# A change to a kernel

A Trainium2 kernel in Tile. Each change is traced through the code before it is run; then its result is given, and at the end why.

## The inputs

From the reference program:

~~~python
kernel_name = 'mk_xattn_ffn_d2_seqx_r4_8e1316'
~~~

The reference program's inputs, by name, type and shape:

~~~text
x: float32 [16, 112, 256]
ctx_1024: float32 [16, 375, 256]
mask_1x1xSxS2_ff0: float32 [1, 1, 112, 375]
mask_BxS_bk1: bool [16, 112]
L0_xattn_wq: float32 [256, 256]
L0_xattn_wk: float32 [256, 256]
L0_xattn_wv: float32 [256, 256]
L0_xattn_wo: float32 [256, 256]
L0_ffn_wr: float32 [8, 256]
L0_ffn_w1: float32 [8, 256, 1024]
L0_ffn_b1: float32 [8, 1024]
L0_ffn_w2: float32 [8, 1024, 256]
L0_ffn_b2: float32 [8, 256]
L1_ffn_gate_w: float32 [256, 8]
L1_ffn_w1: float32 [8, 256, 1024]
L1_ffn_w2: float32 [8, 1024, 256]
L1_ffn_w3: float32 [8, 256, 1024]
~~~

## The kernel

This version passes the check below.

~~~python
from contextlib import ExitStack
import concourse.bass as bass
import concourse.tile as tile
from concourse import mybir
from concourse.masks import make_identity
from concourse._compat import with_exitstack
F32 = mybir.dt.float32
I32 = mybir.dt.int32
U32 = mybir.dt.uint32
U8 = mybir.dt.uint8
AF = mybir.ActivationFunctionType
ALU = mybir.AluOpType
AX = mybir.AxisListType
PSUM = bass.MemoryType.PSUM
DRAM = bass.MemoryType.DRAM
B, S, S2, D = 16, 112, 375, 256
H, HD = 16, 16
E, F = 8, 1024
KC = D // 128
FC = F // 128
NK, KT = 3, 125
T = B * S
TOP_K = 2
CAP = max(8, int(max(1, T * TOP_K // E) * 1.25))
NJ = CAP // S
ROWS = E * CAP
G = 4
EPS = 1e-5
NEG_BIG = 1.0e9
BIG = 3.0e38
JITTER2 = 0.02
assert CAP == NJ * S and S2 == NK * KT
@with_exitstack
def xattn_ffn_kernel(ctx: ExitStack, tc: tile.TileContext, a: dict, out: bass.AP):
    nc = tc.nc
    const = ctx.enter_context(tc.tile_pool(name="const", bufs=1))
    dram = ctx.enter_context(tc.tile_pool(name="dram", bufs=1, space=DRAM))
    wpool = ctx.enter_context(tc.tile_pool(name="wpool", bufs=3))
    small = ctx.enter_context(tc.tile_pool(name="small", bufs=2))
    ident = const.tile([128, 128], F32, name="ident")
    make_identity(nc, ident)
    ones = const.tile([S, S], F32, name="ones")
    nc.gpsimd.memset(ones, 1.0)
    before = const.tile([S, S], F32, name="before")
    nc.gpsimd.affine_select(
        out=before, in_=ones, pattern=[[1, S]], compare_op=ALU.is_gt, fill=0.0, base=0, channel_multiplier=-1
    )
    iota8 = const.tile([S, E], F32, name="iota8")
    nc.gpsimd.iota(iota8, pattern=[[1, E]], base=0, channel_multiplier=0, allow_small_or_imprecise_dtypes=True)
    spare = const.tile([S, 1], F32, name="spare")
    nc.gpsimd.iota(spare, pattern=[[0, 1]], base=ROWS, channel_multiplier=1, allow_small_or_imprecise_dtypes=True)
    eps = const.tile([128, 1], F32, name="eps")
    nc.gpsimd.memset(eps, EPS)
    zeros = const.tile([128, D], F32, name="zeros")
    nc.gpsimd.memset(zeros, 0.0)
    xg = dram.tile([ROWS + S, D], F32, name="xg")
    yg = dram.tile([ROWS + S, D], F32, name="yg")
    x = const.tile([S, B, D], F32, name="x")
    nc.sync.dma_start(out=x, in_=a["x"].rearrange("b s d -> s b d"))
    gates = const.tile([S, B, TOP_K], F32, name="gates")
    dest = const.tile([S, B, TOP_K], I32, name="dest")
    macc = const.tile([S, B + 1, E], F32, name="macc")
    nc.gpsimd.memset(macc[:, 0, :], 0.0)
    bias1 = const.tile([S, B], F32, name="bias1")
    wrT = const.tile([128, KC, E], F32, name="wrT")
    gw = const.tile([128, KC, E], F32, name="gw")
    b1T = const.tile([128, E, FC], F32, name="b1T")
    w_te = const.tile([S, B, E], F32, name="w_te")
    mv4 = const.tile([S, B, 2], F32, name="mv4")
    def w_in(src, e, name):
        t = wpool.tile([128, KC, F], F32, tag="w", name=f"{name}_{e}")
        nc.sync.dma_start(out=t, in_=src[e].rearrange("(k p) f -> p k f", p=128))
        return t
    def w_out(src, e, name, pool=wpool):
        t = pool.tile([128, FC, D], F32, tag="w", name=f"{name}_{e}")
        nc.sync.dma_start(out=t, in_=src[e].rearrange("(k p) d -> p k d", p=128))
        return t
    def stats(mv, j, xt):
        st = small.tile([S, 6], F32, tag="st", name="st")
        nc.vector.bn_stats(out=st, in_=xt)
        nc.vector.bn_aggr(out=mv[:, j, :], in_=st)
    def rstd_of(mv, n):
        r = small.tile([S, n], F32, tag=f"rstd{n}", name="rstd")
        nc.scalar.activation(r, mv[:, :, 1], AF.Sqrt, bias=eps[:S])
        nc.vector.reciprocal(r, r)
        return r
    def normed(pool, mv, rstd, j, xt, tag, bufs=2):
        xn = pool.tile([S, D], F32, tag=tag, name=tag, bufs=bufs)
        nc.vector.tensor_scalar(xn, xt, mv[:, j, 0:1], rstd[:, j : j + 1], ALU.subtract, ALU.mult)
        return xn
    def transposed(psum, tag, dst, src):
        ps = psum.tile([128, KC, S], F32, tag=tag, name="ps_t")
        for k in range(KC):
            nc.tensor.transpose(ps[:, k, :], src[:, k * 128 : (k + 1) * 128], ident[:S, :S])
        nc.scalar.copy(dst, ps)
    def top2(lg):
        srt = small.tile([S, G, 8], F32, tag="srt", name="srt")
        ind = small.tile([S, G, 8], U32, tag="ind", name="ind")
        for j in range(G):
            nc.vector.max(srt[:, j, :], lg[:, j, :])
            nc.vector.max_index(ind[:, j, :], srt[:, j, :], lg[:, j, :])
        num = small.tile([S, G, TOP_K], F32, tag="num", name="num")
        nc.vector.tensor_copy(num, ind[:, :, 0:TOP_K])
        oh = small.tile([S, G, TOP_K, E], F32, tag="oh", name="oh")
        full = [S, G, TOP_K, E]
        nc.vector.tensor_tensor(
            oh,
            iota8.unsqueeze(1).unsqueeze(1).to_broadcast(full),
            num.unsqueeze(3).to_broadcast(full),
            ALU.is_equal,
        )
        return srt, num, oh
    cstack = ExitStack()
    cpool = cstack.enter_context(tc.tile_pool(name="cpool", bufs=1))
    c_nat = [cpool.tile([KT, NK, D], F32, name=f"c_{b}") for b in range(B)]
    c_T = [cpool.tile([128, KC, S2], F32, name=f"cT_{b}") for b in range(B)]
    with tc.tile_pool(name="aw", bufs=1) as aw, tc.tile_pool(name="ap", bufs=2) as ap, tc.tile_pool(
        name="ps_sc", bufs=4, space=PSUM
    ) as ps_sc, tc.tile_pool(name="ps_t", bufs=2, space=PSUM) as ps_t, tc.tile_pool(
        name="ps_a", bufs=1, space=PSUM
    ) as ps_a:
        wq = aw.tile([128, KC, D], F32, name="wq")
        wk = aw.tile([128, KC, D], F32, name="wk")
        wv = aw.tile([128, KC, D], F32, name="wv")
        wo = aw.tile([128, KC, D], F32, name="wo")
        nmask = aw.tile([S, S2], F32, name="nmask")
        mrow = aw.tile([B, S], U8, name="mrow")
        wr_nat = aw.tile([E, D], F32, name="wr_nat")
        b1_nat = aw.tile([E * FC, 128], F32, name="b1_nat")
        def load_c(b):
            nc.sync.dma_start(out=c_nat[b], in_=a["ctx_1024"][b].rearrange("(c p) d -> p c d", p=KT))
        for t, n in ((wq, "wq"), (wk, "wk")):
            nc.scalar.dma_start(out=t, in_=a[f"L0_xattn_{n}"].rearrange("(k p) f -> p k f", p=128))
        load_c(0)
        for t, n in ((wv, "wv"), (wo, "wo")):
            nc.scalar.dma_start(out=t, in_=a[f"L0_xattn_{n}"].rearrange("(k p) f -> p k f", p=128))
        nc.sync.dma_start(out=nmask, in_=a["mask_1x1xSxS2_ff0"][0, 0])
        load_c(1)
        nc.sync.dma_start(out=mrow, in_=a["mask_BxS_bk1"])
        nc.sync.dma_start(out=wr_nat, in_=a["L0_ffn_wr"])
        nc.sync.dma_start(out=gw, in_=a["L1_ffn_gate_w"].rearrange("(k p) e -> p k e", p=128))
        nc.sync.dma_start(out=b1_nat, in_=a["L0_ffn_b1"].rearrange("e (k p) -> (e k) p", p=128))
        for b in range(2, B):
            load_c(b)
        nc.sync.dma_start(
            out=xg[0:ROWS, :].rearrange("(p r) d -> p r d", p=128),
            in_=zeros.unsqueeze(1).to_broadcast([128, ROWS // 128, D]),
        )
        nc.sync.dma_start(out=yg[ROWS : ROWS + S, :], in_=zeros[:S, :])
        w1_next, w2_next = w_in(a["L0_ffn_w1"], 0, "w1"), w_out(a["L0_ffn_w2"], 0, "w2")
        wqp = aw.tile([128, KC, 2, D], F32, name="wqp")
        nc.gpsimd.memset(wqp, 0.0)
        for k in range(KC):
            for p in range(2):
                nc.gpsimd.tensor_copy(
                    wqp[:, k, p, :].rearrange("q (h two d) -> q h two d", two=2, d=HD)[:, :, p, :],
                    wq[:, k, :].rearrange("q (h two d) -> q h two d", two=2, d=HD)[:, :, p, :],
                )
        nc.vector.tensor_scalar(nmask, nmask, -1.0, None, ALU.mult)
        mv1 = aw.tile([S, B, 2], F32, name="mv1")
        for b in range(B):
            stats(mv1, b, x[:, b, :])
        rstd1 = aw.tile([S, B], F32, name="rstd1")
        nc.scalar.activation(rstd1, mv1[:, :, 1], AF.Sqrt, bias=eps[:S])
        nc.vector.reciprocal(rstd1, rstd1)
        mrow_f = aw.tile([B, S], F32, name="mrow_f")
        nc.vector.tensor_copy(mrow_f, mrow)
        psm = ps_t.tile([128, 512], F32, tag="t", name="psm")
        nc.tensor.transpose(psm[:S, :B], mrow_f, ident[:B, :B])
        nc.vector.tensor_scalar(bias1, psm[:S, :B], NEG_BIG, -NEG_BIG, ALU.mult, ALU.add)
        psr = ps_t.tile([128, 512], F32, tag="t", name="psr")
        for k in range(KC):
            nc.tensor.transpose(psr[:, k * E : (k + 1) * E], wr_nat[:, k * 128 : (k + 1) * 128], ident[:E, :E])
        nc.vector.tensor_copy(wrT, psr[:, : KC * E].rearrange("p (k e) -> p k e", e=E))
        psb = ps_t.tile([128, 512], F32, tag="t", name="psb")
        nc.tensor.transpose(psb[:, : E * FC], b1_nat, ident[: E * FC, : E * FC])
        nc.vector.tensor_copy(b1T, psb[:, : E * FC].rearrange("p (e k) -> p e k", k=FC))
        QB = 2
        qTs, kTs, vs, mv2s = {}, {}, {}, {}
        def prep_q(g):
            xnT = ap.tile([128, KC, QB * S], F32, tag="xnT", name="xnT")
            for j in range(QB):
                xn = normed(ap, mv1, rstd1, g * QB + j, x[:, g * QB + j, :], "xn")
                transposed(ps_t, "t", xnT[:, :, j * S : (j + 1) * S], xn)
            qT = ap.tile([128, KC, 2, QB * S], F32, tag="qT", name="qT")
            for c in range(KC):
                for p in range(2):
                    ps = ps_a.tile([128, QB * S], F32, tag="m", name="ps_q")
                    for k in range(KC):
                        nc.tensor.matmul(
                            ps,
                            wqp[:, k, p, c * 128 : (c + 1) * 128],
                            xnT[:, k, :],
                            start=(k == 0),
                            stop=(k == KC - 1),
                        )
                    nc.scalar.mul(qT[:, c, p, :], ps, -1.0 / HD**0.5)
            qTs[g] = qT
        def prep_c(b):
            for k in range(KC):
                ps = ps_t.tile([128, S2], F32, tag="t", name="ps_c")
                for c in range(NK):
                    nc.tensor.transpose(
                        ps[:, c * KT : (c + 1) * KT], c_nat[b][:, c, k * 128 : (k + 1) * 128], ident[:KT, :KT]
                    )
                nc.scalar.copy(c_T[b][:, k, :], ps)
        def prep_kv(b):
            kT = ap.tile([128, KC, S2], F32, tag="kT", name="kT")
            for c in range(KC):
                ps = ps_a.tile([128, S2], F32, tag="m", name="ps_k")
                for k in range(KC):
                    nc.tensor.matmul(
                        ps,
                        wk[:, k, c * 128 : (c + 1) * 128],
                        c_T[b][:, k, :],
                        start=(k == 0),
                        stop=(k == KC - 1),
                    )
                nc.scalar.copy(kT[:, c, :], ps)
            v = ap.tile([KT, NK, D], F32, tag="v", name="v")
            for c in range(NK):
                ps = ps_a.tile([KT, D], F32, tag="m", name="ps_v")
                for k in range(KC):
                    nc.tensor.matmul(
                        ps,
                        c_T[b][:, k, c * KT : (c + 1) * KT],
                        wv[:, k, :],
                        start=(k == 0),
                        stop=(k == KC - 1),
                    )
                nc.vector.tensor_copy(v[:, c, :], ps)
            kTs[b], vs[b] = kT, v
        def scores(b, c, p, nmx, ssum):
            qT, kT = qTs[b // QB], kTs[b]
            q0 = (b % QB) * S
            ps = []
            for i in range(4):
                r = slice(32 * i, 32 * i + 32)
                t = ps_sc.tile([S, S2], F32, tag="sc", name="ps_s")
                nc.tensor.matmul(t, qT[r, c, p, q0 : q0 + S], kT[r, c, :], start=True, stop=True)
                ps.append(t)
            got = []
            for i in range(4):
                h = 8 * c + 2 * i + p
                s = ap.tile([S, S2], F32, tag="s", name="s", bufs=6)
                nc.vector.tensor_tensor_reduce(
                    out=s,
                    in0=ps[i],
                    in1=nmask,
                    scale=1.0,
                    scalar=BIG,
                    op0=ALU.add,
                    op1=ALU.min,
                    accum_out=nmx[:, h : h + 1],
                )
                nc.scalar.activation(
                    s, s, AF.Exp, bias=nmx[:, h : h + 1], scale=-1.0, accum_out=ssum[:, h : h + 1]
                )
                got.append((h, s))
            return got
        def values(b, got, av):
            for n, (h, s) in enumerate(got):
                pt = ps_t.tile([KT, NK, S], F32, tag="t", name="ps_at")
                for c in range(NK):
                    nc.tensor.transpose(pt[:, c, :], s[:, c * KT : (c + 1) * KT], ident[:S, :S])
                aT = ap.tile([KT, NK, S], F32, tag="aT", name="aT", bufs=3)
                if n % 2:
                    nc.scalar.copy(aT, pt)
                else:
                    nc.vector.tensor_copy(aT, pt)
                for c in range(NK):
                    nc.tensor.matmul(
                        av[:, h * HD : (h + 1) * HD],
                        aT[:, c, :],
                        vs[b][:, c, h * HD : (h + 1) * HD],
                        start=(c == 0),
                        stop=(c == NK - 1),
                    )
        def finish_attn(b, av, ssum):
            rs = ap.tile([S, H], F32, tag="rs", name="rs")
            nc.vector.reciprocal(rs, ssum)
            o = ap.tile([S, D], F32, tag="o", name="o")
            nc.vector.tensor_tensor(
                o.rearrange("s (h d) -> s h d", d=HD),
                av.rearrange("s (h d) -> s h d", d=HD),
                rs.unsqueeze(2).to_broadcast([S, H, HD]),
                ALU.mult,
            )
            oT = ap.tile([128, KC, S], F32, tag="oT", name="oT")
            transposed(ps_t, "t", oT, o)
            ps = ps_a.tile([S, D], F32, tag="m", name="ps_o")
            for k in range(KC):
                nc.tensor.matmul(ps, oT[:, k, :], wo[:, k, :], start=(k == 0), stop=(k == KC - 1))
            nc.vector.tensor_tensor(x[:, b, :], ps, x[:, b, :], ALU.add)
            g = b // G
            if b % G == 0:
                mv2s[g] = small.tile([S, G, 2], F32, tag="mv", name="mv2")
            stats(mv2s[g], b % G, x[:, b, :])
            if b % G == G - 1:
                route0(g)
        def route0(g):
            rstd = rstd_of(mv2s[g], G)
            psl = ps_a.tile([S, G, E], F32, tag="m", name="ps_l")
            xns = []
            for j in range(G):
                xn = normed(ap, mv2s[g], rstd, j, x[:, g * G + j, :], "xn2", 6)
                xns.append(xn)
                xT = ap.tile([128, KC, S], F32, tag="oT", name="xT")
                transposed(ps_t, "t", xT, xn)
                for k in range(KC):
                    nc.tensor.matmul(
                        psl[:, j, :], xT[:, k, :], wrT[:, k, :], start=(k == 0), stop=(k == KC - 1)
                    )
            lg = small.tile([S, G, E], F32, tag="lg", name="lg")
            nc.vector.tensor_copy(lg, psl)
            srt, num, oh = top2(lg)
            t0 = g * G
            e2 = small.tile([S, G], F32, tag="e2", name="e2")
            nc.vector.tensor_tensor(e2, srt[:, :, 1], srt[:, :, 0], ALU.subtract)
            nc.scalar.activation(e2, e2, AF.Exp)
            den = small.tile([S, G], F32, tag="den", name="den")
            nc.vector.tensor_scalar(den, e2, 1.0, None, ALU.add)
            nc.vector.reciprocal(gates[:, t0 : t0 + G, 0], den)
            nc.vector.tensor_tensor(gates[:, t0 : t0 + G, 1], e2, gates[:, t0 : t0 + G, 0], ALU.mult)
            m = small.tile([S, G, E], F32, tag="m", name="m")
            nc.vector.tensor_tensor(m, oh[:, :, 0, :], oh[:, :, 1, :], ALU.add)
            for j in range(G):
                nc.vector.tensor_tensor(macc[:, t0 + j + 1, :], macc[:, t0 + j, :], m[:, j, :], ALU.add)
            psp = ps_a.tile([S, G, E], F32, tag="m", name="ps_p")
            nc.tensor.matmul(psp, before, m, start=True, stop=False)
            nc.tensor.matmul(psp, ones, macc[:, t0 : t0 + G, :], start=False, stop=True)
            pr = small.tile([S, G, TOP_K, E], F32, tag="pr", name="pr")
            nc.vector.tensor_tensor(pr, oh, psp.unsqueeze(2).to_broadcast([S, G, TOP_K, E]), ALU.mult)
            pos = small.tile([S, G, TOP_K], F32, tag="pos", name="pos")
            nc.vector.tensor_reduce(pos, pr, AX.X, ALU.add)
            keep = small.tile([S, G, TOP_K], F32, tag="keep", name="keep")
            nc.vector.tensor_scalar(keep, pos, float(CAP), None, ALU.is_lt)
            row = small.tile([S, G, TOP_K], F32, tag="row", name="row")
            nc.vector.scalar_tensor_tensor(row, num, float(CAP), pos, ALU.mult, ALU.add)
            nc.vector.scalar_tensor_tensor(row, row, spare, keep, ALU.subtract, ALU.mult)
            nc.vector.tensor_scalar(dest[:, t0 : t0 + G, :], row, spare, None, ALU.add)
            for j in range(G):
                for k in range(TOP_K):
                    nc.gpsimd.indirect_dma_start(
                        out=xg[:, :],
                        out_offset=bass.IndirectOffsetOnAxis(ap=dest[:, t0 + j, k : k + 1], axis=0),
                        in_=xns[j],
                        in_offset=None,
                    )
        prep_q(0)
        prep_c(0)
        prep_kv(0)
        pending = None
        for b in range(B):
            nmx = ap.tile([S, H], F32, tag="nmx", name="nmx")
            ssum = ap.tile([S, H], F32, tag="ssum", name="ssum")
            av = ps_a.tile([S, D], F32, tag="av", name="av")
            for n in range(4):
                got = scores(b, n // 2, n % 2, nmx, ssum)
                if pending is not None:
                    pb, pgot, pav, psum_, last = pending
                    values(pb, pgot, pav)
                    if last:
                        finish_attn(pb, pav, psum_)
                pending = (b, got, av, ssum, n == 3)
                if b + 1 < B:
                    if n == 0:
                        prep_c(b + 1)
                    if n == 1:
                        prep_kv(b + 1)
                    if n == 2 and (b + 1) % QB == 0:
                        prep_q((b + 1) // QB)
        pb, pgot, pav, psum_, last = pending
        values(pb, pgot, pav)
        finish_attn(pb, pav, psum_)
    HALVES = ((0, 3), (3, 2))
    with tc.tile_pool(name="fp", bufs=2) as fp, tc.tile_pool(name="ps_ft", bufs=2, space=PSUM) as ps_ft, tc.tile_pool(
        name="ps_fh", bufs=3, space=PSUM
    ) as ps_fh, tc.tile_pool(name="ps_fy", bufs=2, space=PSUM) as ps_fy:
        def load_slots(e):
            t = fp.tile([S, NJ, D], F32, tag="xs", name="xs")
            nc.sync.dma_start(
                out=t, in_=xg[e * CAP : (e + 1) * CAP, :].rearrange("(j p) d -> p j d", p=S)
            )
            b2 = fp.tile([S, D], F32, tag="b2", name="b2")
            nc.sync.dma_start(out=b2, in_=a["L0_ffn_b2"][e : e + 1, :].to_broadcast([S, D]))
            return t, b2
        def hidden0(xsT, w1, e, half):
            j0, nj = HALVES[half]
            hT = fp.tile([128, FC, 3 * S], F32, tag="hT", name="hT")
            for f in range(FC):
                ps = ps_fh.tile([128, 3 * S], F32, tag="h", name="ps_h")
                for k in range(KC):
                    nc.tensor.matmul(
                        ps[:, : nj * S],
                        w1[:, k, f * 128 : (f + 1) * 128],
                        xsT[:, k, j0 * S : (j0 + nj) * S],
                        start=(k == 0),
                        stop=(k == KC - 1),
                    )
                nc.scalar.activation(
                    hT[:, f, : nj * S], ps[:, : nj * S], AF.Gelu_apprx_tanh, bias=b1T[:, e, f : f + 1]
                )
            return hT
        def result0(hT, w2, b2, y, half):
            j0, nj = HALVES[half]
            for j in range(nj):
                ps = ps_fy.tile([S, D], F32, tag="y", name="ps_y")
                for f in range(FC):
                    nc.tensor.matmul(
                        ps, hT[:, f, j * S : (j + 1) * S], w2[:, f, :], start=(f == 0), stop=(f == FC - 1)
                    )
                nc.vector.tensor_tensor(y[:, j0 + j, :], ps, b2, ALU.add)
        def store0(e, y):
            nc.sync.dma_start(out=yg[e * CAP : (e + 1) * CAP, :].rearrange("(j p) d -> p j d", p=S), in_=y)
        nxt = load_slots(0)
        pending = None
        for e in range(E):
            (xs, b2), w1, w2 = nxt, w1_next, w2_next
            if e + 1 < E:
                nxt = load_slots(e + 1)
                w1_next, w2_next = w_in(a["L0_ffn_w1"], e + 1, "w1"), w_out(a["L0_ffn_w2"], e + 1, "w2")
            xsT = fp.tile([128, KC, CAP], F32, tag="xsT", name="xsT")
            for j in range(NJ):
                ps = ps_ft.tile([128, KC, S], F32, tag="t", name="ps_t")
                for k in range(KC):
                    nc.tensor.transpose(ps[:, k, :], xs[:, j, k * 128 : (k + 1) * 128], ident[:S, :S])
                nc.vector.tensor_copy(xsT[:, :, j * S : (j + 1) * S], ps)
            y = fp.tile([S, NJ, D], F32, tag="y", name="y")
            for half in range(2):
                hT = hidden0(xsT, w1, e, half)
                if pending is not None:
                    result0(*pending[0])
                    if pending[1] is not None:
                        store0(*pending[1])
                pending = ((hT, w2, b2, y, half), (e, y) if half else None)
        result0(*pending[0])
        store0(*pending[1])
    with tc.tile_pool(name="bp", bufs=2) as bp, tc.tile_pool(name="ps_bs", bufs=2, space=PSUM) as ps_bs, tc.tile_pool(
        name="ps_bt", bufs=3, space=PSUM
    ) as ps_bt, tc.tile_pool(name="ps_bo", bufs=2, space=PSUM) as ps_bo:
        def combine(t):
            for k in range(TOP_K):
                yt = bp.tile([S, D], F32, tag="yt", name="yt", bufs=6)
                nc.gpsimd.indirect_dma_start(
                    out=yt,
                    out_offset=None,
                    in_=yg[:, :],
                    in_offset=bass.IndirectOffsetOnAxis(ap=dest[:, t, k : k + 1], axis=0),
                )
                nc.vector.scalar_tensor_tensor(
                    x[:, t, :], yt, gates[:, t, k : k + 1], x[:, t, :], ALU.mult, ALU.add
                )
        def attend(b, qT):
            ps = ps_bs.tile([S, S2], F32, tag="s", name="ps_s")
            for k in range(KC):
                nc.tensor.matmul(ps, qT[:, k, :], c_T[b][:, k, :], start=(k == 0), stop=(k == KC - 1))
            s = bp.tile([S, S2], F32, tag="s", name="s", bufs=3)
            nc.vector.tensor_scalar(s, ps, 1.0 / D**0.5, bias1[:, b : b + 1], ALU.mult, ALU.add)
            nm = small.tile([S, 1], F32, tag="nm", name="nm")
            nc.vector.tensor_reduce(nm, s, AX.X, ALU.max, negate=True)
            sm = small.tile([S, 1], F32, tag="sm", name="sm")
            nc.scalar.activation(s, s, AF.Exp, bias=nm, accum_out=sm)
            rs = small.tile([S, 1], F32, tag="rs", name="rs")
            nc.vector.reciprocal(rs, sm)
            pt = ps_bt.tile([KT, NK, S], F32, tag="t", name="ps_at")
            for c in range(NK):
                nc.tensor.transpose(pt[:, c, :], s[:, c * KT : (c + 1) * KT], ident[:S, :S])
            aT = bp.tile([KT, NK, S], F32, tag="aT", name="aT")
            nc.vector.tensor_copy(aT, pt)
            po = ps_bo.tile([S, D], F32, tag="o", name="ps_o")
            for c in range(NK):
                nc.tensor.matmul(po, aT[:, c, :], c_nat[b][:, c, :], start=(c == 0), stop=(c == NK - 1))
            nc.vector.scalar_tensor_tensor(x[:, b, :], po, rs, x[:, b, :], ALU.mult, ALU.add)
        for g in range(B // G):
            mv3 = small.tile([S, G, 2], F32, tag="mv", name="mv3")
            for j in range(G):
                combine(g * G + j)
                stats(mv3, j, x[:, g * G + j, :])
            rstd = rstd_of(mv3, G)
            for j in range(G):
                b = g * G + j
                xn = normed(bp, mv3, rstd, j, x[:, b, :], "xn")
                qT = bp.tile([128, KC, S], F32, tag="qT", name="qT")
                transposed(ps_bt, "t", qT, xn)
                attend(b, qT)
                stats(mv4, b, x[:, b, :])
    cstack.close()
    N = G * S
    with tc.tile_pool(name="gp", bufs=2) as gp, tc.tile_pool(
        name="vpool", bufs=2
    ) as vpool, tc.tile_pool(name="ps_gh", bufs=2, space=PSUM) as ps_gh, tc.tile_pool(
        name="ps_gy", bufs=2, space=PSUM
    ) as ps_gy, tc.tile_pool(name="ps_gt", bufs=2, space=PSUM) as ps_gt:
        xT4 = gp.tile([128, KC, T], F32, name="xT4", bufs=1)
        rstd4 = rstd_of(mv4, B)
        def route1(g):
            psl = ps_gy.tile([S, G, E], F32, tag="y", name="ps_l")
            for j in range(G):
                b = g * G + j
                xn = normed(gp, mv4, rstd4, b, x[:, b, :], "xn")
                transposed(ps_gt, "t", xT4[:, :, b * S : (b + 1) * S], xn)
                for k in range(KC):
                    nc.tensor.matmul(
                        psl[:, j, :], xT4[:, k, b * S : (b + 1) * S], gw[:, k, :], start=(k == 0), stop=(k == KC - 1)
                    )
            lg = small.tile([S, G, E], F32, tag="lg", name="lg")
            nc.vector.tensor_copy(lg, psl)
            srt, num, oh = top2(lg)
            full = [S, G, TOP_K, E]
            thr = srt[:, :, 0:TOP_K].unsqueeze(3).to_broadcast(full)
            ab = small.tile([S, G, E], F32, tag="ab", name="ab")
            nc.vector.scalar_tensor_tensor(ab, lg, -1.0, lg, ALU.mult, ALU.max)
            f = small.tile(full, F32, tag="f", name="f")
            nc.vector.tensor_tensor(f, ab.unsqueeze(2).to_broadcast(full), thr, ALU.max)
            d = small.tile(full, F32, tag="d", name="d")
            nc.vector.tensor_tensor(d, thr, lg.unsqueeze(2).to_broadcast(full), ALU.subtract)
            keep = small.tile(full, F32, tag="keep1", name="keep")
            nc.vector.scalar_tensor_tensor(keep, f, JITTER2, d, ALU.mult, ALU.is_ge)
            nc.vector.tensor_tensor(keep[:, :, 1, :], keep[:, :, 1, :], oh[:, :, 0, :], ALU.is_gt)
            nc.vector.tensor_scalar(d, d, 0.0, None, ALU.max)
            nc.scalar.activation(d, d, AF.Exp, scale=-1.0)
            nc.vector.tensor_tensor(d, d, keep, ALU.mult)
            mult = small.tile([S, G, TOP_K], F32, tag="mult", name="mult")
            nc.vector.tensor_reduce(mult, d, AX.X, ALU.add)
            nc.vector.reciprocal(mult, mult)
            nc.vector.tensor_tensor(f, oh, mult.unsqueeze(3).to_broadcast(full), ALU.mult)
            nc.vector.tensor_tensor(w_te[:, g * G : (g + 1) * G, :], f[:, :, 0, :], f[:, :, 1, :], ALU.add)
        def hidden1(w1, w3, g):
            hT = gp.tile([128, FC, N], F32, tag="hT", name="hT")
            cols = slice(g * N, (g + 1) * N)
            for f in range(FC):
                p1 = ps_gh.tile([128, N], F32, tag="h1", name="ps_h1")
                p3 = ps_gh.tile([128, N], F32, tag="h3", name="ps_h3")
                for w, ps in ((w1, p1), (w3, p3)):
                    for k in range(KC):
                        nc.tensor.matmul(
                            ps,
                            w[:, k, f * 128 : (f + 1) * 128],
                            xT4[:, k, cols],
                            start=(k == 0),
                            stop=(k == KC - 1),
                        )
                si = gp.tile([128, N], F32, tag="si", name="si")
                nc.scalar.activation(si, p1, AF.Silu)
                nc.vector.tensor_tensor(hT[:, f, :], p3, si, ALU.mult)
            return hT
        def result1(hT, w2, e, g):
            for j in range(G):
                t = g * G + j
                ps = ps_gy.tile([S, D], F32, tag="y", name="ps_y")
                for f in range(FC):
                    nc.tensor.matmul(
                        ps, hT[:, f, j * S : (j + 1) * S], w2[:, f, :], start=(f == 0), stop=(f == FC - 1)
                    )
                nc.vector.scalar_tensor_tensor(
                    x[:, t, :], ps, w_te[:, t, e : e + 1], x[:, t, :], ALU.mult, ALU.add
                )
                if e == E - 1:
                    nc.sync.dma_start(out=out[t], in_=x[:, t, :])
        pending = None
        for e in range(E):
            w1, w3 = w_in(a["L1_ffn_w1"], e, "v1"), w_in(a["L1_ffn_w3"], e, "v3")
            w2 = w_out(a["L1_ffn_w2"], e, "v2", vpool)
            for g in range(B // G):
                if e == 0:
                    route1(g)
                hT = hidden1(w1, w3, g)
                if pending is not None:
                    result1(*pending)
                pending = (hT, w2, e, g)
        result1(*pending)
_INS = [
    "x", "ctx_1024", "mask_1x1xSxS2_ff0", "mask_BxS_bk1", "L0_xattn_wq", "L0_xattn_wk", "L0_xattn_wv", "L0_xattn_wo",
    "L0_ffn_wr", "L0_ffn_w1", "L0_ffn_b1", "L0_ffn_w2", "L0_ffn_b2", "L1_ffn_gate_w", "L1_ffn_w1", "L1_ffn_w2",
    "L1_ffn_w3",
]
_OUT = (B, S, D)
def kernel(**inputs):
    import numpy as np
    import concourse.bacc as bacc
    from concourse.bass_utils import run_bass_kernel_spmd
    nc = bacc.Bacc("TRN2", target_bir_lowering=False, num_devices=1)
    arrays, aps = {}, {}
    for name in _INS:
        arr = np.ascontiguousarray(inputs[name])
        arrays[f"in_{name}"] = arr
        aps[name] = nc.dram_tensor(f"in_{name}", arr.shape, mybir.dt.from_np(arr.dtype), kind="ExternalInput").ap()
    out = nc.dram_tensor("out_0", _OUT, F32, kind="ExternalOutput").ap()
    with tile.TileContext(nc) as tc:
        xattn_ffn_kernel(tc, aps, out)
    r = run_bass_kernel_spmd(nc, [arrays], core_ids=[0])
    return r.results[0]["out_0"]
~~~

## The check

Each version is built for the chip and then run in the instruction-level simulator with its race detector on. The run must end, and the outputs must be finite and agree with the reference within bounds. A version can fail by a data race, a semaphore race, a deadlock, NaN or inf, wrong values, a read of memory that it has not written, or a refusal by the build. The simulator fills memory that was never written with NaN and refuses most reads of bytes that still belong to an earlier tile. Tile gives a tile its slot at its first write; tiles of one tag take their slots in the order in which the code first writes them, while other ready work may be reordered; a deadlock over slots is found when the kernel is built.

## Change 1, to the kernel above

~~~diff
--- before.py
+++ after.py
@@ -24,12 +24,15 @@
 CAP = max(8, int(max(1, T * TOP_K // E) * 1.25))
 NJ = CAP // S
 ROWS = E * CAP
+FULL = T
+CAP1 = 640
+ST = 128
 G = 4
 EPS = 1e-5
 NEG_BIG = 1.0e9
 BIG = 3.0e38
 JITTER2 = 0.02
-assert CAP == NJ * S and S2 == NK * KT
+assert CAP == NJ * S and S2 == NK * KT and CAP1 == 5 * ST and (FULL - CAP1) % (3 * ST) == 0
 @with_exitstack
 def xattn_ffn_kernel(ctx: ExitStack, tc: tile.TileContext, a: dict, out: bass.AP):
     nc = tc.nc
@@ -55,6 +58,8 @@
     nc.gpsimd.memset(zeros, 0.0)
     xg = dram.tile([ROWS + S, D], F32, name="xg")
     yg = dram.tile([ROWS + S, D], F32, name="yg")
+    xg1 = dram.tile([E * FULL, D], F32, name="xg1")
+    yg1 = dram.tile([E * FULL, D], F32, name="yg1")
     x = const.tile([S, B, D], F32, name="x")
     nc.sync.dma_start(out=x, in_=a["x"].rearrange("b s d -> s b d"))
     gates = const.tile([S, B, TOP_K], F32, name="gates")
@@ -65,8 +70,11 @@
     wrT = const.tile([128, KC, E], F32, name="wrT")
     gw = const.tile([128, KC, E], F32, name="gw")
     b1T = const.tile([128, E, FC], F32, name="b1T")
-    w_te = const.tile([S, B, E], F32, name="w_te")
-    mv4 = const.tile([S, B, 2], F32, name="mv4")
+    mults = const.tile([S, B, TOP_K], F32, name="mults")
+    dest1 = const.tile([S, B, TOP_K], I32, name="dest1")
+    macc1 = const.tile([S, B + 1, E], F32, name="macc1")
+    nc.gpsimd.memset(macc1[:, 0, :], 0.0)
+    most = const.tile([1, 1], I32, name="most")
     def w_in(src, e, name):
         t = wpool.tile([128, KC, F], F32, tag="w", name=f"{name}_{e}")
         nc.sync.dma_start(out=t, in_=src[e].rearrange("(k p) f -> p k f", p=128))
@@ -110,6 +118,19 @@
             ALU.is_equal,
         )
         return srt, num, oh
+    def places(psum, tag, acc, t0, oh):
+        m = small.tile([S, G, E], F32, tag="m", name="m")
+        nc.vector.tensor_tensor(m, oh[:, :, 0, :], oh[:, :, 1, :], ALU.add)
+        for j in range(G):
+            nc.vector.tensor_tensor(acc[:, t0 + j + 1, :], acc[:, t0 + j, :], m[:, j, :], ALU.add)
+        psp = psum.tile([S, G, E], F32, tag=tag, name="ps_p")
+        nc.tensor.matmul(psp, before, m, start=True, stop=False)
+        nc.tensor.matmul(psp, ones, acc[:, t0 : t0 + G, :], start=False, stop=True)
+        pr = small.tile([S, G, TOP_K, E], F32, tag="pr", name="pr")
+        nc.vector.tensor_tensor(pr, oh, psp.unsqueeze(2).to_broadcast([S, G, TOP_K, E]), ALU.mult)
+        pos = small.tile([S, G, TOP_K], F32, tag="pos", name="pos")
+        nc.vector.tensor_reduce(pos, pr, AX.X, ALU.add)
+        return pos
     cstack = ExitStack()
     cpool = cstack.enter_context(tc.tile_pool(name="cpool", bufs=1))
     c_nat = [cpool.tile([KT, NK, D], F32, name=f"c_{b}") for b in range(B)]
@@ -322,17 +343,7 @@
             nc.vector.tensor_scalar(den, e2, 1.0, None, ALU.add)
             nc.vector.reciprocal(gates[:, t0 : t0 + G, 0], den)
             nc.vector.tensor_tensor(gates[:, t0 : t0 + G, 1], e2, gates[:, t0 : t0 + G, 0], ALU.mult)
-            m = small.tile([S, G, E], F32, tag="m", name="m")
-            nc.vector.tensor_tensor(m, oh[:, :, 0, :], oh[:, :, 1, :], ALU.add)
-            for j in range(G):
-                nc.vector.tensor_tensor(macc[:, t0 + j + 1, :], macc[:, t0 + j, :], m[:, j, :], ALU.add)
-            psp = ps_a.tile([S, G, E], F32, tag="m", name="ps_p")
-            nc.tensor.matmul(psp, before, m, start=True, stop=False)
-            nc.tensor.matmul(psp, ones, macc[:, t0 : t0 + G, :], start=False, stop=True)
-            pr = small.tile([S, G, TOP_K, E], F32, tag="pr", name="pr")
-            nc.vector.tensor_tensor(pr, oh, psp.unsqueeze(2).to_broadcast([S, G, TOP_K, E]), ALU.mult)
-            pos = small.tile([S, G, TOP_K], F32, tag="pos", name="pos")
-            nc.vector.tensor_reduce(pos, pr, AX.X, ALU.add)
+            pos = places(ps_a, "m", macc, t0, oh)
             keep = small.tile([S, G, TOP_K], F32, tag="keep", name="keep")
             nc.vector.tensor_scalar(keep, pos, float(CAP), None, ALU.is_lt)
             row = small.tile([S, G, TOP_K], F32, tag="row", name="row")
@@ -438,7 +449,9 @@
         store0(*pending[1])
     with tc.tile_pool(name="bp", bufs=2) as bp, tc.tile_pool(name="ps_bs", bufs=2, space=PSUM) as ps_bs, tc.tile_pool(
         name="ps_bt", bufs=3, space=PSUM
-    ) as ps_bt, tc.tile_pool(name="ps_bo", bufs=2, space=PSUM) as ps_bo:
+    ) as ps_bt, tc.tile_pool(name="ps_bo", bufs=2, space=PSUM) as ps_bo, tc.tile_pool(
+        name="ps_bl", bufs=1, space=PSUM
+    ) as ps_bl:
         def combine(t):
             for k in range(TOP_K):
                 yt = bp.tile([S, D], F32, tag="yt", name="yt", bufs=6)
@@ -451,6 +464,51 @@
                 nc.vector.scalar_tensor_tensor(
                     x[:, t, :], yt, gates[:, t, k : k + 1], x[:, t, :], ALU.mult, ALU.add
                 )
+        def route1(g):
+            rstd = rstd_of(mv4s[g], G)
+            psl = ps_bl.tile([S, G, E], F32, tag="l", name="ps_l")
+            xns = []
+            for j in range(G):
+                b = g * G + j
+                xn = normed(bp, mv4s[g], rstd, j, x[:, b, :], "xn2", 6)
+                xns.append(xn)
+                xT = bp.tile([128, KC, S], F32, tag="xT", name="xT")
+                transposed(ps_bt, "t", xT, xn)
+                for k in range(KC):
+                    nc.tensor.matmul(
+                        psl[:, j, :], xT[:, k, :], gw[:, k, :], start=(k == 0), stop=(k == KC - 1)
+                    )
+            lg = small.tile([S, G, E], F32, tag="lg", name="lg")
+            nc.vector.tensor_copy(lg, psl)
+            srt, num, oh = top2(lg)
+            full = [S, G, TOP_K, E]
+            thr = srt[:, :, 0:TOP_K].unsqueeze(3).to_broadcast(full)
+            ab = small.tile([S, G, E], F32, tag="ab", name="ab")
+            nc.vector.scalar_tensor_tensor(ab, lg, -1.0, lg, ALU.mult, ALU.max)
+            f = small.tile(full, F32, tag="f", name="f")
+            nc.vector.tensor_tensor(f, ab.unsqueeze(2).to_broadcast(full), thr, ALU.max)
+            d = small.tile(full, F32, tag="d", name="d")
+            nc.vector.tensor_tensor(d, thr, lg.unsqueeze(2).to_broadcast(full), ALU.subtract)
+            keep = small.tile(full, F32, tag="keep1", name="keep")
+            nc.vector.scalar_tensor_tensor(keep, f, JITTER2, d, ALU.mult, ALU.is_ge)
+            nc.vector.tensor_tensor(keep[:, :, 1, :], keep[:, :, 1, :], oh[:, :, 0, :], ALU.is_gt)
+            nc.vector.tensor_scalar(d, d, 0.0, None, ALU.max)
+            nc.scalar.activation(d, d, AF.Exp, scale=-1.0)
+            nc.vector.tensor_tensor(d, d, keep, ALU.mult)
+            t0 = g * G
+            mult = mults[:, t0 : t0 + G, :]
+            nc.vector.tensor_reduce(mult, d, AX.X, ALU.add)
+            nc.vector.reciprocal(mult, mult)
+            pos = places(ps_bl, "l", macc1, t0, oh)
+            nc.vector.scalar_tensor_tensor(dest1[:, t0 : t0 + G, :], num, float(FULL), pos, ALU.mult, ALU.add)
+            for j in range(G):
+                for k in range(TOP_K):
+                    scatter = nc.gpsimd.indirect_dma_start(
+                        out=xg1[:, :],
+                        out_offset=bass.IndirectOffsetOnAxis(ap=dest1[:, t0 + j, k : k + 1], axis=0),
+                        in_=xns[j],
+                        in_offset=None,
+                    )
         def attend(b, qT):
             ps = ps_bs.tile([S, S2], F32, tag="s", name="ps_s")
             for k in range(KC):
@@ -472,7 +530,9 @@
             for c in range(NK):
                 nc.tensor.matmul(po, aT[:, c, :], c_nat[b][:, c, :], start=(c == 0), stop=(c == NK - 1))
             nc.vector.scalar_tensor_tensor(x[:, b, :], po, rs, x[:, b, :], ALU.mult, ALU.add)
+        mv4s = {}
         for g in range(B // G):
+            mv4s[g] = bp.tile([S, G, 2], F32, tag="mv4", name="mv4")
             mv3 = small.tile([S, G, 2], F32, tag="mv", name="mv3")
             for j in range(G):
                 combine(g * G + j)
@@ -484,92 +544,99 @@
                 qT = bp.tile([128, KC, S], F32, tag="qT", name="qT")
                 transposed(ps_bt, "t", qT, xn)
                 attend(b, qT)
-                stats(mv4, b, x[:, b, :])
+                stats(mv4s[g], j, x[:, b, :])
+            route1(g)
+        pst = ps_bl.tile([S, G, E], F32, tag="l", name="ps_n")
+        nc.tensor.matmul(pst[:, 0, :], ones, macc1[:, B, :], start=True, stop=True)
+        nc.vector.tensor_reduce(most, pst[0:1, 0, :], AX.X, ALU.max)
     cstack.close()
-    N = G * S
     with tc.tile_pool(name="gp", bufs=2) as gp, tc.tile_pool(
         name="vpool", bufs=2
     ) as vpool, tc.tile_pool(name="ps_gh", bufs=2, space=PSUM) as ps_gh, tc.tile_pool(
         name="ps_gy", bufs=2, space=PSUM
     ) as ps_gy, tc.tile_pool(name="ps_gt", bufs=2, space=PSUM) as ps_gt:
-        xT4 = gp.tile([128, KC, T], F32, name="xT4", bufs=1)
-        rstd4 = rstd_of(mv4, B)
-        def route1(g):
-            psl = ps_gy.tile([S, G, E], F32, tag="y", name="ps_l")
-            for j in range(G):
-                b = g * G + j
-                xn = normed(gp, mv4, rstd4, b, x[:, b, :], "xn")
-                transposed(ps_gt, "t", xT4[:, :, b * S : (b + 1) * S], xn)
+        MAXT = 3
+        def slots1(e, r0, nt):
+            xs = gp.tile([ST, CAP1 // ST, D], F32, tag="xs", name="xs")
+            row = e * FULL + r0
+            nc.sync.dma_start(
+                out=xs[:, :nt, :], in_=xg1[row : row + nt * ST, :].rearrange("(j p) d -> p j d", p=ST)
+            )
+            xT = gp.tile([128, KC, CAP1], F32, tag="xT", name="xT")
+            for j in range(nt):
+                ps = ps_gt.tile([128, KC, ST], F32, tag="t", name="ps_t")
                 for k in range(KC):
-                    nc.tensor.matmul(
-                        psl[:, j, :], xT4[:, k, b * S : (b + 1) * S], gw[:, k, :], start=(k == 0), stop=(k == KC - 1)
-                    )
-            lg = small.tile([S, G, E], F32, tag="lg", name="lg")
-            nc.vector.tensor_copy(lg, psl)
-            srt, num, oh = top2(lg)
-            full = [S, G, TOP_K, E]
-            thr = srt[:, :, 0:TOP_K].unsqueeze(3).to_broadcast(full)
-            ab = small.tile([S, G, E], F32, tag="ab", name="ab")
-            nc.vector.scalar_tensor_tensor(ab, lg, -1.0, lg, ALU.mult, ALU.max)
-            f = small.tile(full, F32, tag="f", name="f")
-            nc.vector.tensor_tensor(f, ab.unsqueeze(2).to_broadcast(full), thr, ALU.max)
-            d = small.tile(full, F32, tag="d", name="d")
-            nc.vector.tensor_tensor(d, thr, lg.unsqueeze(2).to_broadcast(full), ALU.subtract)
-            keep = small.tile(full, F32, tag="keep1", name="keep")
-            nc.vector.scalar_tensor_tensor(keep, f, JITTER2, d, ALU.mult, ALU.is_ge)
-            nc.vector.tensor_tensor(keep[:, :, 1, :], keep[:, :, 1, :], oh[:, :, 0, :], ALU.is_gt)
-            nc.vector.tensor_scalar(d, d, 0.0, None, ALU.max)
-            nc.scalar.activation(d, d, AF.Exp, scale=-1.0)
-            nc.vector.tensor_tensor(d, d, keep, ALU.mult)
-            mult = small.tile([S, G, TOP_K], F32, tag="mult", name="mult")
-            nc.vector.tensor_reduce(mult, d, AX.X, ALU.add)
-            nc.vector.reciprocal(mult, mult)
-            nc.vector.tensor_tensor(f, oh, mult.unsqueeze(3).to_broadcast(full), ALU.mult)
-            nc.vector.tensor_tensor(w_te[:, g * G : (g + 1) * G, :], f[:, :, 0, :], f[:, :, 1, :], ALU.add)
-        def hidden1(w1, w3, g):
-            hT = gp.tile([128, FC, N], F32, tag="hT", name="hT")
-            cols = slice(g * N, (g + 1) * N)
+                    nc.tensor.transpose(ps[:, k, :], xs[:, j, k * 128 : (k + 1) * 128], ident)
+                nc.vector.tensor_copy(xT[:, :, j * ST : (j + 1) * ST], ps)
+            return xT
+        def hidden1(w1, w3, xT, j0, nt):
+            n = nt * ST
+            hT = gp.tile([128, FC, MAXT * ST], F32, tag="hT", name="hT")
             for f in range(FC):
-                p1 = ps_gh.tile([128, N], F32, tag="h1", name="ps_h1")
-                p3 = ps_gh.tile([128, N], F32, tag="h3", name="ps_h3")
+                p1 = ps_gh.tile([128, MAXT * ST], F32, tag="h1", name="ps_h1")
+                p3 = ps_gh.tile([128, MAXT * ST], F32, tag="h3", name="ps_h3")
                 for w, ps in ((w1, p1), (w3, p3)):
                     for k in range(KC):
                         nc.tensor.matmul(
-                            ps,
+                            ps[:, :n],
                             w[:, k, f * 128 : (f + 1) * 128],
-                            xT4[:, k, cols],
+                            xT[:, k, j0 * ST : j0 * ST + n],
                             start=(k == 0),
                             stop=(k == KC - 1),
                         )
-                si = gp.tile([128, N], F32, tag="si", name="si")
-                nc.scalar.activation(si, p1, AF.Silu)
-                nc.vector.tensor_tensor(hT[:, f, :], p3, si, ALU.mult)
+                si = gp.tile([128, MAXT * ST], F32, tag="si", name="si")
+                nc.scalar.activation(si[:, :n], p1[:, :n], AF.Silu)
+                nc.vector.tensor_tensor(hT[:, f, :n], p3[:, :n], si[:, :n], ALU.mult)
             return hT
-        def result1(hT, w2, e, g):
-            for j in range(G):
-                t = g * G + j
-                ps = ps_gy.tile([S, D], F32, tag="y", name="ps_y")
+        def result1(hT, w2, row, nt):
+            y = gp.tile([ST, MAXT, D], F32, tag="y", name="y")
+            for j in range(nt):
+                ps = ps_gy.tile([ST, D], F32, tag="y", name="ps_y")
                 for f in range(FC):
                     nc.tensor.matmul(
-                        ps, hT[:, f, j * S : (j + 1) * S], w2[:, f, :], start=(f == 0), stop=(f == FC - 1)
-                    )
-                nc.vector.scalar_tensor_tensor(
-                    x[:, t, :], ps, w_te[:, t, e : e + 1], x[:, t, :], ALU.mult, ALU.add
-                )
-                if e == E - 1:
-                    nc.sync.dma_start(out=out[t], in_=x[:, t, :])
+                        ps, hT[:, f, j * ST : (j + 1) * ST], w2[:, f, :], start=(f == 0), stop=(f == FC - 1)
+                    )
+                nc.vector.tensor_copy(y[:, j, :], ps)
+            nc.sync.dma_start(
+                out=yg1[row : row + nt * ST, :].rearrange("(j p) d -> p j d", p=ST), in_=y[:, :nt, :]
+            )
+        def weights1(e):
+            w1, w3 = w_in(a["L1_ffn_w1"], e, "v1"), w_in(a["L1_ffn_w3"], e, "v3")
+            return w1, w3, w_out(a["L1_ffn_w2"], e, "v2", vpool)
         pending = None
+        xT = slots1(0, 0, CAP1 // ST)
         for e in range(E):
-            w1, w3 = w_in(a["L1_ffn_w1"], e, "v1"), w_in(a["L1_ffn_w3"], e, "v3")
-            w2 = w_out(a["L1_ffn_w2"], e, "v2", vpool)
-            for g in range(B // G):
-                if e == 0:
-                    route1(g)
-                hT = hidden1(w1, w3, g)
+            w1, w3, w2 = weights1(e)
+            xT_next = None
+            for j0, nt in ((0, 3), (3, 2)):
+                hT = hidden1(w1, w3, xT, j0, nt)
+                if j0 == 0 and e + 1 < E:
+                    xT_next = slots1(e + 1, 0, CAP1 // ST)
                 if pending is not None:
                     result1(*pending)
-                pending = (hT, w2, e, g)
+                pending = (hT, w2, e * FULL + j0 * ST, nt)
+            xT = xT_next
         result1(*pending)
+        n_most = nc.values_load(most[0:1, 0:1], min_val=0, max_val=T)
+        with tc.If(n_most > CAP1):
+            for e in range(E):
+                w1, w3, w2 = weights1(e)
+                for r0 in range(CAP1, FULL, MAXT * ST):
+                    hT = hidden1(w1, w3, slots1(e, r0, MAXT), 0, MAXT)
+                    result1(hT, w2, e * FULL + r0, MAXT)
+        for t in range(B):
+            for k in range(TOP_K):
+                yt = gp.tile([S, D], F32, tag="yt", name="yt", bufs=8)
+                nc.gpsimd.indirect_dma_start(
+                    out=yt,
+                    out_offset=None,
+                    in_=yg1[:, :],
+                    in_offset=bass.IndirectOffsetOnAxis(ap=dest1[:, t, k : k + 1], axis=0),
+                )
+                nc.vector.scalar_tensor_tensor(
+                    x[:, t, :], yt, mults[:, t, k : k + 1], x[:, t, :], ALU.mult, ALU.add
+                )
+            nc.sync.dma_start(out=out[t], in_=x[:, t, :])
 _INS = [
     "x", "ctx_1024", "mask_1x1xSxS2_ff0", "mask_BxS_bk1", "L0_xattn_wq", "L0_xattn_wk", "L0_xattn_wv", "L0_xattn_wo",
     "L0_ffn_wr", "L0_ffn_w1", "L0_ffn_b1", "L0_ffn_w2", "L0_ffn_b2", "L1_ffn_gate_w", "L1_ffn_w1", "L1_ffn_w2",
~~~

### Trace

**Step 1. The hunks, in order.**
- Constants: `FULL = T` = 1792, `CAP1 = 640`, `ST = 128`. The assert needs 640 == 5·128 and (1792−640) % 384 == 0, and 1152 = 3·384.
- DRAM tiles `xg1` and `yg1`, each [14336, 256].
- Const pool: `w_te` and `mv4` go; `mults`, `dest1`, `macc1`, `most` come. `macc1[:, 0, :]` gets a memset.
- `places` is factored out of `route0`.
- Third phase: PSUM pool `ps_bl` (1 buffer), `route1` with tags `xn2`, `xT`, `l`, and scatters into `xg1`; a per-group `mv4`; `most`.
- Last phase: `slots1`, `hidden1`, `result1`, `weights1`, a static part over 640 rows per expert, a `tc.If` for the rest, then gathers from `yg1`.

**Step 2. SBUF in the attention phase.** Is there room? Per partition, padded to 32 bytes:
- const: 20160 for the kept tiles + 832 new = 20992 (before, 20160 + 640 = 20800).
- wpool: 3·8192 = 24576.
- small: tags `rstd16` (64) and `mult` (32) vanish, so 2·2304 = 4608 (before, 4800).
- cpool: 16·(3072+3008) = 97280.
- aw: 16096.
- ap: 48384.

The sum is 211936 against about 212,800. Const grows by 192 and small shrinks by 192, so the total equals the old one. It fits.

**Step 3. SBUF and PSUM later.** The third phase adds `xn2` 6144, `xT` 1792 and a small `mv4`, while aw and ap are gone, so there is ample room. Its banks are 2+3+2+1 = 8. In the last phase `cstack.close()` frees cpool, and gp takes about 62 KB. Its banks are `h1` 2, `h3` 2, `y` 2, `t` 2 = 8. A `p1` tile of 384 fp32 is 1536 bytes, inside one bank, and `[128, 2, 128]` fp32 is 1024 bytes. Both counts are exactly full and legal.

**Step 4. `places`.** Does `route0` keep its meaning? It passes `ps_a`, `"m"`, `macc`, `t0`, `oh`. The same instructions are emitted in the same order. `psl` was copied to `lg` before `psp` takes the slot. Unchanged.

**Step 5. `route1` slots.** `psl` and `psp` share the one `l` buffer. `nc.vector.tensor_copy(lg, psl)` is the last reader of `psl` and depends on nothing that needs `psp`, so the slot is released. `xn2` has 6 buffers: group 0 holds four, and group 1 takes two free ones and two more once the scatters of group 0 have read theirs. The scatters of group 0 need `dest1` and the `xn2` tiles of group 0 and none of group 1's `xn2`, so no cycle forms. `mv4s[g]` has all four columns written by `stats(mv4s[g], j, ...)` before `rstd_of`.

**Step 6. Accumulation groups.** `psl[:, j, :]` is opened and closed for each j before the next one opens, so clearing the bank's bits at the next `start` harms no open sum. In `places` the second matmul covers the same bytes as the first. Good.

**Step 7. Indices.** For g = 0, `macc1[:, 0, :]` is zero, and position is the count of earlier tokens for that expert, within the batch through `before` and across batches through `ones`. For g = 3 it reads `macc1[:, 12:16, :]`, written by earlier trips and this one. `dest1 = num·1792 + pos` is at most 14335, exact in fp32, and within `xg1`. A token's two experts differ, so rows are unique.

**Step 8. `most`.** `ones` times `macc1[:, B, :]` sums over 112 partitions and gives total counts on every row. The reduce reads partition 0 and writes one int32 in SBUF. The maximum is an exact integer no larger than 1792, which agrees with `max_val=T`. How the builder treats an int32 output of a max reduction the Trainium skill does not say; no sum is accumulated here.

**Step 9. Who writes the rows that `slots1` reads?** For e = 0 the load is `xg1[0:640, :]`; for e = 3 it is rows 5376 to 6015; for e = 7, rows 12544 to 13183. The only writes to `xg1` are the scatters in `route1`. They store 16·112·2 = 3584 rows in all. The eight static loads read 8·640 = 5120 rows. Even with perfect placement, 5120 − 3584 = 1536 rows read by the loads have no writer, whatever the routing is. At an average count of 448, rows 448 to 639 of each expert are unwritten.

Does any fill cover them? The zero DMA from `zeros` goes to `xg[0:ROWS, :]` and to `yg[ROWS : ROWS + S, :]`. Nothing of the kind targets `xg1`. The memset list covers `macc`, `macc1`, `zeros`, `ones`, `eps` and `wqp`. The suspicion stands: the first `slots1(0, 0, 5)` reads bytes never written unless expert 0 happens to have at least 640 tokens, and some expert must fall short.

**Step 10. Would those rows matter to the values?** They hold NaN in the simulator. A transpose and the hidden matmuls keep a slot's data in its own column, and `result1` keeps it in its own row. The gathers take only rows named by `dest1`. Thus the final output might stay finite if nothing checked. The check, however, fails on a read of unwritten memory. Harmlessness of the values does not remove the read.

**Step 11. Expert pipeline.** For e = 0, `hidden1` (3 tiles), then `slots1(1, ...)`, then `hidden1` (2 tiles), then `result1` with row 0 and nt 3. `xT` has two buffers for current and next. `hT` has two for current and pending. e = 7 leaves `xT_next` None and uses it no more. `row = e*FULL + j0*ST` gives 12544 and 12928 for e = 7. No cycle.

**Step 12. Conditional part and gathers.** `r0` runs 640, 1024, 1408, each with 384 rows, ending at 1792. When taken, it also reads unfilled rows. Gathers read `yg1[:, :]` rows at positions below the count, which the static part or the branch has written, and Tile orders the DRAM tile's accesses. `mults` replaces `w_te` with the same factor per chosen expert, and each batch is stored after its two adds.

**Step 13. Weighing.** Space, banks, slots, indices and order close. The fault that remains is certain on every schedule: the static loads take 5120 rows of `xg1` where only 3584 were stored. It is met at the DMA load in `slots1`, before the NaN it carries reaches a compute instruction. The forecast is a read of never-written memory; a report as NaN on the way is the nearest alternative.

Verdict before the run: it reads memory that it has not written, or goes out of bounds (chance of passing: 12 in 100).

### Result

The version produced NaN or inf.

~~~text
NonfiniteError: xg1_85 has 4864 nan elements, 2.96875%
~~~

## Trying a fix

Step 9 found it: 4864 NaN elements at 2.96875% make a 163840-element view, 640 rows of `xg1`, 19 of them unwritten. `xg1` needs a fill before the scatters. `yg1` also has unwritten rows inside its gathers' `yg1[:, :]`, so it gets one too.

~~~diff
--- before.py
+++ after.py
@@ -169,4 +169,9 @@
         )
         nc.sync.dma_start(out=yg[ROWS : ROWS + S, :], in_=zeros[:S, :])
+        for buf in (xg1, yg1):
+            nc.sync.dma_start(
+                out=buf[:, :].rearrange("(p r) d -> p r d", p=128),
+                in_=zeros.unsqueeze(1).to_broadcast([128, E * FULL // 128, D]),
+            )
         w1_next, w2_next = w_in(a["L0_ffn_w1"], 0, "w1"), w_out(a["L0_ffn_w2"], 0, "w2")
         wqp = aw.tile([128, KC, 2, D], F32, name="wqp")
~~~

14336 rows are 128 times 112, so each fill covers its whole tile, and Tile orders it before the later scatters or stores. Empty slots then carry zeros, which stay finite through Silu and the matmuls. No SBUF or PSUM is added. The remaining risk lies in what the first fault hid: the value load of `most`, the `tc.If` body if a count exceeds 640, and the final gathers, none of which the message shows to have run. Chance of passing: 80 in 100.

The patched version passed the check.

The pass confirms that the missing fill of `xg1` was the fault (not run on a chip). The patch cures it: empty slots hold zeros, also for the loads in the `tc.If`. It gives up no part of the change; the scatters in `route1` now wait for the fill. "`yg1` also has unwritten rows" holds only where the `tc.If` is skipped; its body stores rows 640 to 1791 of each expert. The `yg1` half was not tested alone, so its need is not proven.

## Why change 1 failed

The rule comes from the check: a load must not carry never-written bytes, even into slots that no gather takes. Rows stored by routing vary with the data, while `slots1` loads fixed blocks, so each row that a scatter may skip needs a writer before the load.

Before the change the last feed-forward had no such rows: `xT4` was written for all T tokens in `route1`. In the first feed-forward, `xg` had its zero fill over `xg[0:ROWS, :]`.

On a chip those rows hold leftover DRAM data. The gathers take only rows named by `dest1`, and the FFN matmuls keep slots apart. What the transpose against `ident` does with a leftover NaN there is unclear (not run).

The trace in hindsight. Step 9 decided the case and holds: it set the rows stored against the rows loaded and looked for a fill. The result reports NaN in `xg1` itself, the form that step 13 ranked as the nearest alternative to a refused read. Step 9's 448 is only an average; the reported load lacks 19 rows. Step 8's open point, the int32 output of the maximum, did not stop the patched version, which keeps that line and passes.

To carry over. When a change scatters a data-dependent number of rows into a fresh DRAM buffer and then loads fixed-size blocks, compare rows stored with rows loaded and look for a fill of the rest, even if later gathers skip those rows.
